# A change to a kernel

A Trainium2 kernel in raw Bass. Each change is traced through the code before it is run; then its result is given, and at the end why.

## The inputs

From the reference program:

~~~python
kernel_name = 'mk_macaron_d1_jaxref_r8_d0baf5'
~~~

The reference program's inputs, by name, type and shape:

~~~text
L0_attn_x: float32 [4, 1024, 128]
L0_attn_w_q12: float32 [128, 256]
L0_attn_w_k12: float32 [128, 256]
L0_attn_w_v: float32 [128, 128]
L0_attn_lambda_q1: float32 [128]
L0_attn_lambda_k1: float32 [128]
L0_attn_lambda_q2: float32 [128]
L0_attn_lambda_k2: float32 [128]
L0_ffn_Wr: float32 [8, 128]
L0_ffn_br: float32 [8]
L0_ffn_W1: float32 [8, 512, 128]
L0_ffn_b1: float32 [8, 512]
L0_ffn_W2: float32 [8, 128, 512]
L0_ffn_b2: float32 [8, 128]
L0_ffn_gamma: float32 [128]
L0_ffn_beta: float32 [128]
~~~

## The kernel

This version passes the check below. Parts that the changes do not touch are left out, as marked.

~~~python
import concourse.bass as bass
from concourse import mybir
from contextlib import ExitStack
F32 = mybir.dt.float32
F32R = mybir.dt.float32r
I32 = mybir.dt.int32
ALU = mybir.AluOpType
ACT = mybir.ActivationFunctionType
AX_X = mybir.AxisListType.X
PE, DVE, ACTE = mybir.EngineType.PE, mybir.EngineType.DVE, mybir.EngineType.Activation
P = 128
class Steps:
# ... lines 13 to 18 left out
def macaron_kernel(nc, x_in, w_q12, w_k12, w_v, lq1, lk1, lq2, lk2, Wr, br, W1, b1, W2, b2, gamma, beta, out):
    BATCHES, S, D = x_in.shape
    E, F, _ = W1.shape
    TB = S // P
# ... lines 23 to 25 left out
    PAIRS = 2 * TB
    GB = BATCHES // 2
    GN = GB * S
# ... lines 29 to 43 left out
    with ctx:
        def sb(name, cols, dt=F32, parts=P):
            return ctx.enter_context(nc.sbuf_tensor(name, [parts, cols], dt))
        def sem(name):
            return ctx.enter_context(nc.semaphore(name))
        banks = ctx.enter_context(nc.psum_tensor("banks", [P, 8 * 512], F32))
        def bank(i, a=0, b=512):
            return banks[:, i * 512 + a:i * 512 + b]
# ... lines 52 to 81 left out
        GT = GN // P
# ... lines 83 to 91 left out
        sum_r = sb("sum_r", TB * D)
        xnTh, xnTl = sb("xnTh", S, F32R), sb("xnTl", S, F32R)
        xh, xl = xnTh[:, 0:2 * P], xnTl[:, 0:2 * P]
        tgtT = sum_r
# ... lines 96 to 98 left out
        p1 = [scratch[:, i * S:(i + 1) * S] for i in range(3)]
        p2 = [scratch[:, (3 + i) * S:(4 + i) * S] for i in range(2)]
# ... lines 101 to 109 left out
        zb = sb("zb", PAIRS * D)
# ... lines 111 to 114 left out
        cmp1, after, found = zb[:, 0:E * GT], lent(PAIRS * E), lent(PAIRS)
# ... lines 116 to 120 left out
        zs = [zb, scratch[:, free:free + PAIRS * D], scratch[:, free + PAIRS * D:free + 2 * PAIRS * D], scratch[:, 0:PAIRS * D]]
        free += 2 * PAIRS * D
        sums = [sum_r] + [scratch[:, free + i * TB * D:free + (i + 1) * TB * D] for i in range(BATCHES - 1)]
        nb = sb("nb", 2 * TB)
        l1, l2 = sb("l1", TB), sb("l2", TB)
# ... lines 126 to 128 left out
        (router_loaded, router_ready, w_loaded, small_loaded, masks_made, pool_step, dve_step, wT_ps, w_half, w1_sb, w2_sb, wr_ps,
         lam_in, lam_ps, lam_exp, ln_stats, ln_rstd, rows_ready, rows_copied, tgtT_ps, tgtT_sb, logits_ps, lg_read,
         gap_ready, gap_exp, cnt_ready, prefix_ps, slots_ready, table_ready, pads_sent,
         xT_ps, xh_ready, xl_ready, h_ps, h_sb, hT_ps, hT_sb, y_ps, y_sb,
         z_used, xn_ready, xnT_ps, xnTh_sb, xnTl_sb, qkT_ps, qkT_sb, M_ps, M_sb, xm_ps, xmh_sb, xml_sb,
         s_ps, nb_ready, p_ready, diff_ready, dT_ps, dT_sb, oT_ps, oT_sb, o_ps, values_added, beta_added,
         ss_ready, so_ready, weighted, token_added, scaled, gained, merged, x_done, stored) = (sem(n) for n in (
            "router_loaded", "router_ready", "w_loaded", "small_loaded", "masks_made", "pool_step", "dve_step", "wT_ps", "w_half",
            "w1_sb", "w2_sb", "wr_ps", "lam_in", "lam_ps", "lam_exp", "ln_stats", "ln_rstd", "rows_ready",
            "rows_copied", "tgtT_ps", "tgtT_sb", "logits_ps", "lg_read", "gap_ready", "gap_exp", "cnt_ready",
            "prefix_ps", "slots_ready", "table_ready", "pads_sent", "xT_ps", "xh_ready",
            "xl_ready", "h_ps", "h_sb", "hT_ps", "hT_sb", "y_ps", "y_sb", "z_used", "xn_ready",
            "xnT_ps", "xnTh_sb", "xnTl_sb", "qkT_ps", "qkT_sb", "M_ps", "M_sb", "xm_ps", "xmh_sb", "xml_sb",
            "s_ps", "nb_ready", "p_ready", "diff_ready", "dT_ps", "dT_sb", "oT_ps", "oT_sb", "o_ps",
            "values_added", "beta_added", "ss_ready", "so_ready", "weighted", "token_added", "scaled", "gained", "merged", "x_done", "stored"))
# ... lines 144 to 182 left out
        def expert_offset(eng, table, step, s):
            _, values = nc.values_load_multi_w_load_instructions(
                table[0:1, s:s + 1], engines=[eng], min_val=0, max_val=(E - 1) * step,
                skip_runtime_bounds_check_because="VectorE clamps the table to the last expert")
            return values[0]
        def sent(T, r):
            return 16 * -(-(T - r) // RING)
        def y_gone(T):
            r = T % RING
            return (y_written[r], sent(T, r)) if T - RING < SLOTS else (y_sent[r], sent(T, r) - sent(SLOTS, r))
        N_SMALL = 10
        GROUPS = TB // QG
        Y_BEHIND = 12
        FIND_AT = (8, GSLOTS + 1)
        GATHER_AT = GSLOTS + 1
        MERGE_AT = GATHER_AT + 9
        MERGING = dict(zip(range(6), [1] * 6)) | {9: 2, 10: 2, 11: 2, 12: 1, 13: 2, 14: 2, 16: 1, 17: 1, 18: 1, 19: 1, 20: 2, 21: 2, 22: 1}
        STATS_AT, TURN_AT = 1, 9
# ... lines 201 to 206 stand in the diff
            eng.sem_inc(went_by, 1)
        block = ctx.enter_context(nc.Block())
        @block.sync
        def _(sp):
            for b in range(BATCHES):
                sp.dma_start(x[:, b * TB * D:(b + 1) * TB * D], x_v[b]).then_inc(x_loaded[b], 16)
            sp.dma_start(raw1.rearrange("f (g d) -> f g d", d=D), W1.rearrange("e (c f) d -> f (e c) d", f=P)).then_inc(w_loaded, 16)
            sp.dma_start(raw2.rearrange("d (e f) -> d e f", e=E), W2.rearrange("e d f -> d e f")).then_inc(w_loaded, 16)
            sp.dma_start(qkw[:, 0:2 * D], w_q12).then_inc(small_loaded, 16)
            sp.dma_start(qkw[:, 2 * D:4 * D], w_k12).then_inc(small_loaded, 16)
            sp.dma_start(wv[:, :], w_v).then_inc(small_loaded, 16)
            for i, l in enumerate((lq1, lk1, lq2, lk2)):
# ... lines 219 to 228 left out
            def group_ready(p, g):
                sp.wait_ge(table_ready, 2 * p + g + 1)
                sp.wait_ge(pads_sent, 16 * (2 + E * (2 * p + g + 1)))
                for par in range(2):
                    sp.wait_ge(rows_sent[par], 16 * PAIRS * (2 * p + g + 1))
# ... lines 234 to 268 left out
            sp.wait_ge(dT_ps, TB * BATCHES)
            for s in range(SLOTS):
# ... lines 271 to 277 left out
                if s == GSLOTS + 10:
                    all_sent(0)
                    for b in range(GB):
                        sp.dma_start(zs[b][:, :], results_v[b]).then_inc(zs_loaded[b], 16)
            all_sent(1)
            for b in range(GB, BATCHES):
# ... lines 284 to 289 left out
        def _(pool):
# ... lines 291 to 311 left out
            def rstd(n):
                wait_apart(pool, (ln_stats, n + 1))
                steps.then(pool.tensor_scalar(rs[n % LN], mv[n % LN][:, :, 1], EPS, 0.0, ALU.add, ALU.add))
                steps.then(pool.tensor_tensor(rs[n % LN], rs[n % LN], nhalf[:, :], ALU.pow))
                steps.then(pool.tensor_tensor(nm[n % LN], mv[n % LN][:, :, 0], rs[n % LN], ALU.mult))
                pool.tensor_scalar(nm[n % LN], nm[n % LN], -1.0, 0.0, ALU.mult, ALU.add).then_inc(ln_rstd, 1)
# ... lines 318 to 321 left out
            def scatter(p, b, pieces=range(2 * TB)):
                if pieces[0] == 0:
                    wait_apart(pool, (slots_ready, BATCHES * p + b + 1), (rows_copied, BATCHES * p + b + 1))
                for i in pieces:
                    j, k = i // 2, i % 2
                    pool.indirect_dma_start(rows[b // GB], bass.IndirectOffsetOnAxis(slot_v[:, b, j, k:k + 1], 0),
                                            rows_of(p, b)[:, j, k, :], None).then_inc(rows_sent[b % 2], 16)
            def gather(b, pieces):
                for i in pieces:
                    j, k = i // 2, i % 2
                    if i == 0:
                        wait_apart(pool, (found_rows, b + 1))
                    if i % TB == 0 and b:
                        wait_apart(pool, (z_used, 2 * b + i // TB - 1))
                    pool.indirect_dma_start(zb[:, i * D:(i + 1) * D], None, yrows[b // GB],
                                            bass.IndirectOffsetOnAxis(slot[:, b * PAIRS + i:b * PAIRS + i + 1], 0)).then_inc(z_loaded[i // TB], 16)
# ... lines 338 to 347 left out
            def value_scale(b, g):
                pool.wait_ge(ss_ready, GROUPS * b + g + 1)
                part = slice(g * QG, (g + 1) * QG)
                steps.then(pool.tensor_scalar(so[:, part], ss[:, part], OUT_GAIN / D, OUT_GAIN * EPS, ALU.mult, ALU.add))
                steps.then(pool.tensor_tensor(so[:, part], so[:, part], nhalf[:, 0:QG], ALU.pow))
                pool.tensor_tensor(so[:, part], so[:, part], r1[:, part], ALU.mult).then_inc(so_ready, 1)
            def merge_add(b):
                pool.wait_ge(scaled, b)
                rb = sum_r[:, :].rearrange("p (j d) -> p j d", j=TB)
# ... lines 357 to 359 left out
                pool.tensor_tensor(xb, xb, sum_r[:, :], ALU.add).then_inc(merged, 1)
# ... lines 361 to 363 left out
            def gain(b):
                pool.wait_ge(scaled, BATCHES + b)
                rb = sums[b][:, :].rearrange("p (j d) -> p j d", j=TB)
                pool.tensor_tensor(rb, rb, gammab[:, :].unsqueeze(1).broadcast_to([P, TB, D]), ALU.mult).then_inc(gained, 1)
            for b in range(BATCHES):
                rstd(b)
            for b in range(GB):
                scatter(0, b)
            for s in range(SLOTS):
                wait_apart(pool, (y_sb, s + 1))
                if s < 2 * PAIRS:
                    scatter(0, GB + s // PAIRS, range(s % PAIRS, s % PAIRS + 1))
                if 2 * PAIRS <= s < 2 * PAIRS + BATCHES:
                    add_beta(0, s - 2 * PAIRS)
                if s == GATHER_AT:
                    all_written(0)
                if GATHER_AT <= s < GATHER_AT + 2 * PAIRS:
                    i = s - GATHER_AT
                    gather(i // PAIRS, range(i % PAIRS, i % PAIRS + 1))
                if s in (MERGE_AT + 12, MERGE_AT + 22):
                    rstd(BATCHES + (s - MERGE_AT - 12) // 10)
# ... lines 385 to 416 stand in the diff
                    i = s - PLACED_AT
                    scatter(1, BATCHES - 1, range(i, i + 1))
                if s in (GSLOTS + 1, GSLOTS + 2, GSLOTS + 3, GSLOTS + 4):
                    add_beta(1, s - GSLOTS - 1)
                if s in (LAST_AT + 4, LAST_AT + 8):
                    add_tokens((s - LAST_AT) // 4 - 1)
                if s in (LAST_AT + 15, LAST_AT + 25):
                    rstd(4 * BATCHES + (s - LAST_AT - 15) // 10)
                if s in (LAST_AT + 19, LAST_AT + 29):
                    gain((s - LAST_AT - 19) // 10)
            for b in range(GB, BATCHES):
                add_tokens(b)
            rstd(4 * BATCHES + 2)
            rstd(4 * BATCHES + 3)
            gain(2)
        @block.scalar
        def _(act):
# ... lines 434 to 442 left out
            def normalise(dst, src, n, tiles=range(TB)):
                act.wait_ge(ln_rstd, n + 1)
                for j in tiles:
                    ins = act.activation(dst(j), src[:, j * D:(j + 1) * D], ACT.Identity, scale=rs[n % LN][:, j:j + 1], bias=nm[n % LN][:, j:j + 1])
                return ins
            def make_rows(p, b, n, tiles=range(TB)):
                if p:
                    act.wait_ge(rows_sent[b % 2], 16 * PAIRS * (BATCHES // 2 + b // 2))
                ins = normalise(lambda j: rows_of(p, b)[:, j, 0, 0:D], x[:, b * TB * D:(b + 1) * TB * D], n, tiles)
                if tiles[-1] == TB - 1:
                    ins.then_inc(rows_ready, 1)
            def make_xn(b, n, tiles=range(TB)):
                ins = normalise(lambda j: xn[b % 2][:, j * D:(j + 1) * D], x[:, b * TB * D:(b + 1) * TB * D], n, tiles)
                if tiles[-1] == TB - 1:
                    ins.then_inc(xn_ready, 1)
            def copy_rows(p, b):
                act.wait_ge(rows_ready, BATCHES * p + b + 1)
                rb = rows_of(p, b)[:, :, 0, 0:D]
                act.activation(rows_of(p, b)[:, :, 1, 0:D], rb, ACT.Copy)
                act.activation(tgt[:, b * TB * D:(b + 1) * TB * D].rearrange("p (j d) -> p j d", j=TB), rb, ACT.Copy).then_inc(rows_copied, 1)
            def copy_tgtT(a, i):
                act.wait_ge(tgtT_ps, 2 * a + i + 1)
                act.activation(tgtT[:, i * 512:(i + 1) * 512], bank(rows_bank(a)), ACT.Copy).then_inc(tgtT_sb, 1)
            def gap(a):
                act.wait_ge(gap_ready, a + 1)
                act.activation(ex[:, :], ex[:, :], ACT.Exp).then_inc(gap_exp, 1)
# ... lines 469 to 479 left out
            def relu_last(p, s):
# ... lines 481 to 486 left out
                act.activation(hT[:, k * F + c * P:k * F + (c + 1) * P], hT_at(k, c), ACT.Relu,
                               bias=biases[:, c:][:, bass.ds(at, 1)], scale=1.0).then_inc(h_rest, 1)
# ... lines 489 to 495 left out
            def copy_xnT(b):
                act.wait_ge(xnT_ps, b + 1)
                act.activation(xnTh[:, :], banks[:, 4 * 512:6 * 512], ACT.Copy).then_inc(xnTh_sb, 1)
            def copy_xm(b):
                for m in range(4):
                    act.wait_ge(xm_ps, 4 * b + m + 1)
                    act.activation(xmh[:, m * 512:(m + 1) * 512], bank(m), ACT.Copy).then_inc(xmh_sb, 1)
            def dT_copy(b, i):
                act.wait_ge(dT_ps, TB * b + i + 1)
                if b and i % QG == 0:
                    act.wait_ge(oT_ps, GROUPS * (b - 1) + i // QG + 1)
                act.activation(dT[i // QG].rearrange("p (k q) -> p k q", k=TB)[:, :, (i % QG) * P:(i % QG + 1) * P],
                               banks[:, 4 * 512:6 * 512].rearrange("p (k q) -> p k q", k=TB), ACT.Copy).then_inc(dT_sb, 1)
            def o_copy(b, g):
                act.wait_ge(oT_ps, GROUPS * b + g + 1)
                act.activation(oT[g], bank(6), ACT.Copy).then_inc(oT_sb, 1)
            def squares(b, g):
                act.wait_ge(o_ps, GROUPS * b + g + 1)
                for q in range(QG):
                    i = g * QG + q
                    ins = act.activation(oT[g][:, q * D:(q + 1) * D], bank(o_bank(b, g), q * P, (q + 1) * P), ACT.Square,
# ... lines 517 to 568 stand in the diff
                for j in tiles:
                    c = (f * TB + j) * 2
                    ins = act.activation(sums[f][:, j * D:(j + 1) * D], zs[f][:, 2 * j * D:(2 * j + 1) * D], ACT.Copy, scale=wts[:, c:c + 1])
                if tiles[-1] == TB - 1:
                    ins.then_inc(weighted, 1)
            def rescale(f, tiles):
                ins = normalise(lambda j: sums[f][:, j * D:(j + 1) * D], sums[f], 4 * BATCHES + f, tiles)
                if tiles[-1] == TB - 1:
                    ins.then_inc(scaled, 1)
            def turned_rows(p, b, n):
                make_rows(p, b, n)
                for i in range(2):
                    copy_tgtT(BATCHES * p + b, i)
                copy_rows(p, b)
# ... lines 583 to 585 left out
            for b in range(BATCHES):
                turned_rows(0, b, b)
                gap(b)
                if b == 0:
                    weights(range(E))
                if b == 1:
                    act.wait_ge(lam_ps, 1)
                    act.activation(lame[:, :], bank(5, 0, 2), ACT.Exp).then_inc(lam_exp, 1)
            n = BATCHES + 1
            act.wait_ge(table_ready, 2)
            for s in range(-2, SLOTS):
                step(0, s)
                if MERGE_AT + 25 <= s < MERGE_AT + 29:
                    j = 2 * (s - MERGE_AT - 25)
                    make_xn(0, n, range(j, j + 2))
            copy_xnT(0)
            copy_xm(0)
# ... lines 603 to 606 left out
            dT_copy(b, TB - 1)
            o_copy(b, 1)
            squares(b, 1)
            for s in range(-2, SLOTS):
                step(1, s)
                if s in (STATS_AT + 6, STATS_AT + 7):
                    j = 4 * (s - STATS_AT - 6)
                    make_rows(1, b, n, range(j, j + 4))
                if s in (TURN_AT, TURN_AT + 2):
                    copy_tgtT(a, (s - TURN_AT) // 2)
                if s == TURN_AT + 3:
                    copy_rows(1, b)
                if s == CHOOSE_AT + 3:
                    gap(a)
                if s == GSLOTS - 1:
                    act.wait_ge(table_ready, 4)
                for f in range(GB):
# ... lines 624 to 626 left out
                    scale = s - LAST_AT - 18 - 10 * f
                    if 0 <= scale < 2:
                        rescale(f, range(4 * scale, 4 * scale + 4))
            for f in range(GB, BATCHES):
# ... lines 631 to 633 left out
        def _(pe):
# ... lines 635 to 657 left out
            def turn_rows(a, i):
                pe.wait_ge(rows_ready, a + 1)
                if i:
                    pe.wait_ge(tgtT_sb, 2 * a + 1)
                elif a:
                    pe.wait_ge(tgtT_sb, 2 * a)
                    if rows_bank(a) == 7:
                        pe.wait_ge(slots_ready, a)
                for j in range(4):
                    ins = pe.transpose(bank(rows_bank(a), j * P, (j + 1) * P), rows_of(*divmod(a, BATCHES))[:, 4 * i + j, 0, 0:D], ident[:, :])
                ins.then_inc(tgtT_ps, 1)
            def logits(a):
                pe.wait_ge(tgtT_sb, 2 * a + 2)
                if a:
                    pe.wait_ge(slots_ready, a)
                lo = bank(7, 0, G).rearrange("p (e t) -> p e t", e=E)
                for j in range(TB):
                    ins = pe.matmul(lo[:, :, j], tgtT[:, j * P:(j + 1) * P], wrT[:, :], start=True, stop=True)
# ... lines 676 to 681 stand in the diff
                r = T % RING
                pe.wait_ge(xt_loaded[r], 16 * (T // RING + 1))
                if T:
                    pe.wait_ge(xl_ready, T)
                pe.transpose(bank(0, 0, P), xt_v[:, r, 0:D], ident[:, :]).then_inc(xT_ps, 1)
            def first(T, at):
                k = T % 2
                pe.wait_ge(xl_ready, T + 1)
                if T >= 2:
                    pe.wait_ge(h_sb, T - 1)
                three(bank(2 + k), xh[:, k * P:(k + 1) * P], xl[:, k * P:(k + 1) * P],
                      w1h[:, bass.ds(at, F)], w1l[:, bass.ds(at, F)]).then_inc(h_ps, 1)
            def turn_h(T):
# ... lines 695 to 727 left out
                if b:
                    pe.wait_ge(dT_sb, TB * b - 2)
                for t in range(TB):
                    ins = pe.transpose(bank(4 + t // 4, (t % 4) * P, (t % 4 + 1) * P), xn[b % 2][:, t * D:(t + 1) * D], ident[:, :])
                ins.then_inc(xnT_ps, 1)
            def multiply_M(b):
                pe.wait_ge(xnTh_sb, b + 1)
                pe.wait_ge(xnTl_sb, b + 1)
                for m in range(4):
                    if b:
                        pe.wait_ge(p_ready, 2 * TB * b - 1 + m // 2)
                    c, h = slice((m // 2) * D, (m // 2 + 1) * D), slice((m % 2) * 512, (m % 2 + 1) * 512)
                    three(bank(m), Mh[:, c], Ml[:, c], xnTh[:, h], xnTl[:, h]).then_inc(xm_ps, 1)
            def scores(b, i):
                for m in range(2):
# ... lines 743 to 748 stand in the diff
            def turn(b, i):
                t = TB * b + i
# ... lines 751 to 756 stand in the diff
            def values(b, g, half):
                if half == 0:
                    pe.wait_ge(dT_sb, TB * b + (g + 1) * QG)
                    if GROUPS * b + g:
                        pe.wait_ge(values_added, GROUPS * b + g)
                for k in range(half * TB // 2, (half + 1) * TB // 2):
                    ins = pe.matmul(bank(6), xn[b % 2][:, k * D:(k + 1) * D], dT[g][:, k * QG * P:(k + 1) * QG * P],
                                    start=(k == 0), stop=(k == TB - 1))
                if half:
                    ins.then_inc(oT_ps, 1)
            def multiply_Wv(b, g):
                pe.wait_ge(oT_sb, GROUPS * b + g + 1)
                if o_bank(b, g) == 7:
                    pe.wait_ge(slots_ready, BATCHES + b)
                for q in range(QG):
                    ins = pe.matmul(bank(o_bank(b, g), q * P, (q + 1) * P), oT[g][:, q * P:(q + 1) * P], wv[:, :], start=True, stop=True)
                ins.then_inc(o_ps, 1)
# ... lines 774 to 808 stand in the diff
            for i in range(2):
                turn_rows(0, i)
            for b in range(BATCHES):
                logits(b)
                prefix(b)
                if b == 0:
                    weights(range(E))
                if b == 1:
                    pe.wait_ge(lam_in, 1)
                    pe.matmul(bank(5, 0, 2), ones[:, :], lamp[:, :], start=True, stop=True).then_inc(lam_ps, 1)
                    pe.wait_ge(small_loaded, 16 * N_SMALL)
                    for m in range(4):
                        ins = pe.transpose(bank(4, m * D, (m + 1) * D), qkw[:, m * D:(m + 1) * D], ident[:, :])
                    ins.then_inc(qkT_ps, 1)
                if b + 1 < BATCHES:
                    for i in range(2):
                        turn_rows(b + 1, i)
# ... lines 826 to 838 left out
            multiply_M(0)
# ... lines 840 to 842 left out
            turn(b, TB - 1)
            for half in range(2):
                values(b, 1, half)
# ... lines 846 to 848 left out
            for s in range(-2, SLOTS + 1):
                if s in (TURN_AT, TURN_AT + 2):
                    turn_rows(a, (s - TURN_AT) // 2)
# ... lines 852 to 854 left out
                if s == TURN_AT + 3:
                    logits(a)
                if s == CHOOSE_AT + 3:
                    prefix(a)
        @block.vector
        def _(dve):
# ... lines 861 to 882 left out
            def linked(ins):
                ins.then_inc(dve_step, 1)
                steps.n += 1
                wait_apart(dve, (dve_step, steps.n))
            def tile_stats(st, src, tiles=range(TB)):
                for j in tiles:
# ... lines 889 to 896 left out
            def sum_tile(j):
                return sum_r[:, j * D:(j + 1) * D]
            def x_stats(b, n):
                if n:
                    dve.wait_ge(ln_stats, n)
                linked(tile_stats(st_x, x_tile(b)))
                batch_stats(st_x, n)
            def read_logits(a):
                dve.wait_ge(logits_ps, a + 1)
                dve.tensor_tensor(by_expert(lg), bank(7, 0, G).rearrange("p (e t) -> p e t", e=E), over_tiles(brb), ALU.add).then_inc(lg_read, 1)
            def choose(a):
                dve.wait_ge(lg_read, a + 1)
                for m, oh in ((m1, oh1), (m2, oh2)):
                    steps.then(dve.tensor_reduce(m[:, :], by_tile(lg), AX_X, ALU.max))
                    steps.then(dve.tensor_tensor(by_tile(eq), by_tile(lg), over_experts(m), ALU.is_equal))
                    yield
                    steps.then(dve.tensor_tensor(eq[:, :], eq[:, :], first[:, :], ALU.mult))
                    steps.then(dve.tensor_reduce(kk[:, :], by_tile(eq), AX_X, ALU.max))
                    yield
                    steps.then(dve.tensor_tensor(by_tile(oh), by_tile(eq), over_experts(kk), ALU.is_equal))
                    if oh is oh1:
                        steps.then(dve.scalar_tensor_tensor(lg[:, :], oh1[:, :], -3.0e38, lg[:, :], ALU.mult, ALU.add))
                        yield
                dve.tensor_tensor(cnt[:, :], oh1[:, :], oh2[:, :], ALU.add).then_inc(cnt_ready, 1)
                dve.tensor_tensor(ex[:, :], m2[:, :], m1[:, :], ALU.subtract).then_inc(gap_ready, 1)
                yield
            def place(a, b):
                par, p = b % 2, a // BATCHES
                if p:
                    dve.wait_ge(rows_sent[par], 16 * PAIRS * (a // 2))
# ... lines 927 to 943 left out
                sf = slotf[:, b * PAIRS:(b + 1) * PAIRS]
                sv = sf.rearrange("p (t k) -> p t k", k=2)
                for k, oh in enumerate((oh1, oh2)):
# ... lines 947 to 949 left out
                dve.tensor_copy(slot[:, b * PAIRS:(b + 1) * PAIRS], sf).then_inc(slots_ready, 1)
                yield
            def at_once(pieces):
                for _ in pieces:
                    pass
            def route(p, b):
                read_logits(BATCHES * p + b)
                at_once(choose(BATCHES * p + b))
                at_once(place(BATCHES * p + b, b))
            def table(g):
# ... lines 960 to 987 left out
            def find(b):
                mine = slotf[:, b * PAIRS:(b + 1) * PAIRS]
                past = after.rearrange("p (i e) -> p i e", e=E)[:, :, 1:E]
                steps.then(dve.tensor_tensor(past, mine.unsqueeze(2).broadcast_to([P, PAIRS, E - 1]),
                                             base[:, 1:E].unsqueeze(1).broadcast_to([P, PAIRS, E - 1]), ALU.is_ge))
                yield
                g = b // GB
                steps.then(dve.tensor_tensor(past, past, shift[:, g * E:(g + 1) * E - 1].unsqueeze(1).broadcast_to([P, PAIRS, E - 1]), ALU.mult))
# ... lines 996 to 998 left out
                dve.wait_ge(rows_sent[b % 2], 16 * PAIRS * (b // GB + 1))
                dve.tensor_tensor(slot[:, b * PAIRS:(b + 1) * PAIRS], found[:, :], mine, ALU.add).then_inc(found_rows, 1)
# ... lines 1001 to 1034 left out
            def first_result(b, tiles, z, r):
                for j in tiles:
# ... lines 1037 to 1039 left out
            def second_result(b, tiles, z, r):
                for j in tiles:
# ... lines 1042 to 1044 left out
            def merge_tiles(b, tiles):
                h = tiles[0] * 2 // TB
                dve.wait_ge(z_loaded[h], 16 * TB * (b + 1))
                steps.then(first_result(b, tiles, zb, sum_r))
                second_result(b, tiles, zb, sum_r).then_inc(z_used, 1)
                dve.wait_ge(z_used, 2 * b + h + 1)
                return tile_stats(st_r, sum_tile, tiles)
            def center(n, r, tiles=range(TB)):
                dve.wait_ge(ln_stats, n + 1)
                for j in tiles:
# ... lines 1055 to 1057 left out
            def add_centered(b, n, r, tiles=range(TB)):
                dve.wait_ge(ln_rstd, n + 1)
                for j in tiles:
# ... lines 1061 to 1063 left out
            def first_merge(n):
                pairs = [range(j, j + 2) for j in range(0, TB, 2)]
                for h in range(2):
                    half = pairs[h * len(pairs) // 2:(h + 1) * len(pairs) // 2]
                    dve.wait_ge(z_loaded[h], 16 * TB)
                    for t in half:
                        steps.then(first_result(0, t, zb, sum_r))
                        yield
                    for t in half:
                        ins = second_result(0, t, zb, sum_r)
# ... lines 1074 to 1077 left out
                    for t in half:
                        ins = tile_stats(st_r, sum_tile, t)
                        if t is pairs[-1]:
                            linked(ins)
# ... lines 1082 to 1084 left out
                for t in pairs:
                    center(n, sum_r, t)
                    yield
                dve.wait_ge(beta_added, 1)
                for t in pairs:
                    steps.then(add_centered(0, n, sum_r, t))
                    yield
                for t in pairs:
                    ins = tile_stats(st_x, x_tile(0), t)
                    if t is pairs[-1]:
                        linked(ins)
# ... lines 1096 to 1098 left out
            def last_route(n):
                b, a = BATCHES - 1, 2 * BATCHES - 1
                add_values(b, 1)
                yield
                for t in (range(0, TB // 2), range(TB // 2, TB)):
                    ins = tile_stats(st_x, x_tile(b), t)
                    if t[-1] == TB - 1:
                        linked(ins)
# ... lines 1107 to 1109 left out
            def last_sums(b, n):
# ... lines 1111 to 1116 left out
                for t in pairs:
                    ins = tile_stats(st_r, lambda j: sums[b][:, j * D:(j + 1) * D], t)
                    if t is pairs[-1]:
                        linked(ins)
# ... lines 1121 to 1132 left out
            def xnT_rest(b):
                dve.wait_ge(xnTh_sb, b + 1)
                dve.tensor_tensor(xnTl[:, :], banks[:, 4 * 512:6 * 512], xnTh[:, :].bitcast(F32), ALU.subtract).then_inc(xnTl_sb, 1)
            def xm_rest(b):
                for m in range(4):
                    h = slice(m * 512, (m + 1) * 512)
                    dve.wait_ge(xmh_sb, 4 * b + m + 1)
                    dve.tensor_tensor(xml[:, h], bank(m), xmh[:, h].bitcast(F32), ALU.subtract).then_inc(xml_sb, 1)
            def add_values(b, g):
                dve.wait_ge(so_ready, GROUPS * b + g + 1)
                for q in range(QG):
                    i = g * QG + q
                    xi = x_tile(b)(i)
                    ins = dve.scalar_tensor_tensor(xi, bank(o_bank(b, g), q * P, (q + 1) * P), so[:, i:i + 1], xi, ALU.mult, ALU.add)
                ins.then_inc(values_added, 1)
                dve.wait_ge(values_added, GROUPS * b + g + 1)
            def attention(b, n):
                def maxima(i):
                    for m in range(2):
                        c = slice(2 * i + m, 2 * i + m + 1)
                        dve.wait_ge(s_ps, 2 * (TB * b + i) + m + 1)
                        dve.tensor_reduce(nb[:, c], banks[:, 2 * m * 512:(2 * m + 2) * 512], AX_X, ALU.max, negate=True).then_inc(nb_ready, 1)
                def difference(i):
                    c = slice(i, i + 1)
                    dve.wait_ge(p_ready, 2 * (TB * b + i) + 2)
                    if i % QG == QG - 1:
                        dve.reciprocal(r1[:, i - QG + 1:i + 1], l1[:, i - QG + 1:i + 1])
                    steps.then(dve.reciprocal(r2[:, c], l2[:, c]))
                    steps.then(dve.tensor_scalar(cc[:, c], l1[:, c], r2[:, c], nlam[:, 0:1], ALU.mult, ALU.mult))
                    pp = p1[(TB * b + i) % 3]
                    dve.scalar_tensor_tensor(pp, p2[i % 2], cc[:, c], pp, ALU.mult, ALU.add).then_inc(diff_ready, 1)
                last, after = b > 0, b < BATCHES - 1
# ... lines 1165 to 1200 stand in the diff
                x_stats(b, b)
            router_weights()
            for b in range(2, BATCHES):
                dve.wait_ge(x_loaded[b], 16)
                x_stats(b, b)
            for b in range(BATCHES):
                route(0, b)
                if b == 0:
                    small_weights()
                    weights(range(E))
                if b == 1:
                    at_once(table(0))
                    minus_lambda()
                    dve.wait_ge(qkT_ps, 1)
                    dve.tensor_copy(qkwT[:, :], bank(4)).then_inc(qkT_sb, 1)
            at_once(table(1))
# ... lines 1217 to 1222 left out
            for s in range(-2, SLOTS + 1):
                step(0, s)
                for g in range(GB):
                    if FIND_AT[g] <= s < FIND_AT[g] + 4 * GB:
                        next(finding[GB * g + (s - FIND_AT[g]) // 4])
                for _ in range(MERGING.get(s - MERGE_AT, 0)):
                    next(merging, None)
            at_once(merging)
            xnT_rest(0)
# ... lines 1232 to 1237 left out
            choosing, placing, tabling = choose(a), place(a, BATCHES - 1), table(1)
            ending = [last_sums(b, n + 1 + b) for b in range(BATCHES)]
            adding = [last_add(b) for b in range(BATCHES)]
            for s in range(-2, SLOTS + 1):
# ... lines 1242 to 1244 left out
                if s == TURN_AT + 3:
                    read_logits(a)
# ... lines 1247 to 1254 left out
                for f in range(GB):
# ... lines 1256 to 1259 left out
            for f in range(GB):
                at_once(adding[f])
            at_once(ending[2])
            at_once(ending[3])
            center(n + BATCHES, sums[BATCHES - 1])
            at_once(adding[2])
# ... lines 1266 to 1271 left out
def kernel(**inputs):
# ... lines 1273 to 1282 left out
    for i, (shape, dtype) in enumerate(_OUTS):
# ... lines 1284 to 1288 left out
~~~

## The check

Each version is built for the chip and then run in the instruction-level simulator with its race detector on. The run must end, and the outputs must be finite and agree with the reference within bounds. A version can fail by a data race, a semaphore race, a deadlock, NaN or inf, wrong values, a read of memory that it has not written, or a refusal by the build. The simulator fills memory that was never written with NaN and refuses most reads of bytes that still belong to an earlier tile.

## Change 1, to the kernel above

~~~diff
--- before.py
+++ after.py
@@ -201,6 +201,10 @@
         CHOOSE_AT = TURN_AT + 4
         PLACED_AT = CHOOSE_AT + 7
         LAST_AT = GSLOTS + 6
+        def halves_of(tiles):
+            return range(tiles * TB // 2, (tiles + 1) * TB // 2)
+        def choose_tile(b):
+            return 0 if b == BATCHES - 1 else 2
         def wait_apart(eng, *waits):
             for sem, v in waits:
                 eng.wait_ge(sem, v)
@@ -385,32 +389,35 @@
             all_written(1)
             n = BATCHES + 2
             for b in range(BATCHES):
-                if b > 1:
-                    scatter(1, b - 2, range(TB))
-                if b < BATCHES - 1:
+                last, after = b > 0, b < BATCHES - 1
+                if b == BATCHES - 1:
+                    scatter(1, b - 3, range(10, PAIRS))
+                if after:
                     rstd(n)
                     n += 1
+                if last:
+                    value_scale(b - 1, 1)
+                    rstd(n)
+                    n += 1
+                if after:
                     merge_add(b + 1)
-                if b:
-                    value_scale(b - 1, 1)
-                if b < 2:
-                    gather(b + 2, range(TB))
-                if b > 1:
-                    scatter(1, b - 2, range(TB, 2 * TB))
-                for _ in range((b > 0) + (b < BATCHES - 1)):
+                    if b < 2:
+                        gather(b + 2, range(4))
                     rstd(n)
                     n += 1
                 if b < 2:
-                    gather(b + 2, range(TB, 2 * TB))
+                    gather(b + 2, range(4, PAIRS))
+                if b == 2:
+                    scatter(1, b - 2, range(10))
+                if b == BATCHES - 1:
+                    scatter(1, b - 2)
                 value_scale(b, 0)
-            scatter(1, BATCHES - 2, range(6))
             value_scale(BATCHES - 1, 1)
             assert n == 4 * BATCHES - 1
             for s in range(SLOTS):
                 send(s)
-                if s % 2 and s < 20:
-                    i = 6 + s // 2
-                    scatter(1, BATCHES - 2, range(i, i + 1))
+                if s < PAIRS:
+                    scatter(1, BATCHES - 2, range(s, s + 1))
                 if s == STATS_AT + 3:
                     rstd(n)
                 if PLACED_AT <= s < PLACED_AT + 2 * TB:
@@ -517,52 +524,63 @@
                                          scale=r1[:, i:i + 1], accum_out=ss[:, i:i + 1])
                 ins.then_inc(ss_ready, 1)
             def attention(b, n):
-                def probabilities(i):
+                def probabilities(i, m):
                     t = TB * b + i
-                    for m, (pp, ll) in enumerate(((p1[t % 3], l1), (p2[t % 2], l2))):
-                        act.wait_ge(nb_ready, 2 * t + m + 1)
-                        if m == 0 and t >= 3:
-                            act.wait_ge(dT_ps, t - 2)
-                        if m == 1 and t >= 2:
-                            act.wait_ge(diff_ready, t - 1)
-                        act.activation(pp, banks[:, 2 * m * 512:(2 * m + 2) * 512], ACT.Exp,
-                                       bias=nb[:, 2 * i + m:2 * i + m + 1], scale=1.0,
-                                       accum_out=ll[:, i:i + 1]).then_inc(p_ready, 1)
+                    pp, ll = ((p1[t % 3], l1), (p2[t % 2], l2))[m]
+                    act.wait_ge(nb_ready, 2 * t + m + 1)
+                    if m == 0 and t >= 3:
+                        act.wait_ge(dT_ps, t - 2)
+                    if m == 1 and t >= 2:
+                        act.wait_ge(diff_ready, t - 1)
+                    act.activation(pp, banks[:, 2 * m * 512:(2 * m + 2) * 512], ACT.Exp,
+                                   bias=nb[:, 2 * i + m:2 * i + m + 1], scale=1.0,
+                                   accum_out=ll[:, i:i + 1]).then_inc(p_ready, 1)
                 last, after = b > 0, b < BATCHES - 1
                 a = BATCHES + b - 1
                 for i in range(TB):
                     if b == 0 and i == 0:
                         for r in range(RING):
                             act.wait_ge(y_written[r], sent(SLOTS, r))
-                    probabilities(i)
+                    if last and i == 2:
+                        o_copy(b - 1, 1)
+                    if i == TB - 1:
+                        if last:
+                            copy_tgtT(a, 0)
+                        o_copy(b, 0)
+                        dT_copy(b, i - 2)
+                        if after:
+                            make_xn(b + 1, n + after + last, halves_of(1))
+                    probabilities(i, 0)
+                    if after and i == TB - 1:
+                        copy_xnT(b + 1)
+                    probabilities(i, 1)
                     if last and i == 0:
                         dT_copy(b - 1, TB - 1)
                     if last and i == 2:
-                        o_copy(b - 1, 1)
-                    if after and i == 2:
-                        normalise(lambda j: sum_r[:, j * D:(j + 1) * D], sum_r, n).then_inc(scaled, 1)
-                    if last and i == 3:
                         squares(b - 1, 1)
-                    if i >= 2:
+                    if 2 <= i < TB - 1:
                         dT_copy(b, i - 2)
-                    if last and i == 5:
-                        make_rows(1, b - 1, n + after)
+                    if b > 1 and i == 1:
+                        copy_rows(1, b - 2)
+                    if b > 1 and i == choose_tile(b) + 1:
+                        gap(a - 1)
+                    if after and i in (2, 3):
+                        ins = normalise(lambda j: sum_r[:, j * D:(j + 1) * D], sum_r, n, halves_of(i - 2))
+                        if i == 3:
+                            ins.then_inc(scaled, 1)
+                    if last and i in (4, 5):
+                        make_rows(1, b - 1, n + after, halves_of(i - 4))
                     if after and i == 6:
-                        make_xn(b + 1, n + after + last)
-                    if last and i == 6:
-                        copy_tgtT(a, 0)
+                        make_xn(b + 1, n + after + last, halves_of(0))
+                if after:
+                    copy_xm(b + 1)
+                squares(b, 0)
                 if last:
                     copy_tgtT(a, 1)
-                o_copy(b, 0)
-                if after:
-                    copy_xnT(b + 1)
-                squares(b, 0)
                 dT_copy(b, TB - 2)
-                if after:
-                    copy_xm(b + 1)
-                if last:
+                if b == BATCHES - 1:
+                    copy_rows(1, b - 1)
                     gap(a)
-                    copy_rows(1, b - 1)
                 return n + 2 * after + last
             def weigh(f, tiles):
                 act.wait_ge(zs_loaded[f], 16)
@@ -676,6 +694,7 @@
                 ins.then_inc(logits_ps, 1)
             def prefix(a):
                 pe.wait_ge(cnt_ready, a + 1)
+                pe.wait_ge(lg_read, a + 1)
                 pe.matmul(bank(7, 0, G), upper[:, :], cnt[:, :], start=True, stop=True)
                 pe.matmul(bank(7, G, 2 * G), ones[:, :], cnt[:, :], start=True, stop=True).then_inc(prefix_ps, 1)
             def turn_x(T):
@@ -743,6 +762,9 @@
                     if i:
                         pe.wait_ge(p_ready, 2 * (TB * b + i) + m - 1)
                     for h in range(2):
+                        if i == 0:
+                            pe.wait_ge(xmh_sb, 4 * b + 2 * m + h + 1)
+                            pe.wait_ge(xml_sb, 4 * b + 2 * m + h + 1)
                         c, k = slice(m * S + i * P, m * S + (i + 1) * P), slice(h * 512, (h + 1) * 512)
                         ins = three(bank(2 * m + h), xmh[:, c], xml[:, c], xnTh[:, k], xnTl[:, k])
                     ins.then_inc(s_ps, 1)
@@ -751,6 +773,9 @@
                 pe.wait_ge(diff_ready, t + 1)
                 if t:
                     pe.wait_ge(dT_sb, t)
+                if i == TB - 2 and b < BATCHES - 1:
+                    pe.wait_ge(xnTh_sb, b + 2)
+                    pe.wait_ge(xnTl_sb, b + 2)
                 for k in range(TB):
                     ins = pe.transpose(bank(4 + k // 4, (k % 4) * P, (k % 4 + 1) * P), p1[t % 3][:, k * P:(k + 1) * P], ident[:, :])
                 ins.then_inc(dT_ps, 1)
@@ -774,35 +799,38 @@
             def attention(b):
                 last, after = b > 0, b < BATCHES - 1
                 a = BATCHES + b - 1
-                pe.wait_ge(xmh_sb, 4 * b + 4)
-                pe.wait_ge(xml_sb, 4 * b + 4)
                 for i in range(TB):
+                    if i == TB - 1:
+                        turn(b, i - 2)
                     scores(b, i)
+                    if b > 1 and i == 0:
+                        logits(a - 1)
                     if last and i == 0:
                         turn(b - 1, TB - 1)
-                    if last and i in (1, 2):
-                        values(b - 1, 1, i - 1)
-                    if last and i == 3:
+                    if last and i == 1:
+                        values(b - 1, 1, 0)
+                        values(b - 1, 1, 1)
+                    if last and i == 2:
                         multiply_Wv(b - 1, 1)
-                    if i >= 2:
+                    if b > 1 and i == choose_tile(b) + 1:
+                        prefix(a - 1)
+                    if 2 <= i < TB - 1:
                         turn(b, i - 2)
-                    if last and i in (6, 7):
-                        turn_rows(a, i - 6)
-                    if i in (6, 7):
-                        values(b, 0, i - 6)
-                if last:
-                    logits(a)
+                    if i == 6:
+                        values(b, 0, 0)
+                        values(b, 0, 1)
+                    if last and i == 6:
+                        turn_rows(a, 0)
                 if after:
                     turn_xn(b + 1)
+                if last:
+                    turn_rows(a, 1)
                 multiply_Wv(b, 0)
                 if after:
-                    pe.wait_ge(xnTh_sb, b + 2)
-                    pe.wait_ge(xnTl_sb, b + 2)
+                    multiply_M(b + 1)
                 turn(b, TB - 2)
-                if after:
-                    multiply_M(b + 1)
-                if last:
-                    pe.wait_ge(lg_read, a + 1)
+                if b == BATCHES - 1:
+                    logits(a)
                     prefix(a)
             router_weights()
             pe.wait_ge(router_ready, 1)
@@ -1165,36 +1193,42 @@
                 a = BATCHES + b - 1
                 for i in range(TB):
                     maxima(i)
+                    if after and i == TB - 1:
+                        xnT_rest(b + 1)
                     if i:
                         difference(i - 1)
+                    if b > 1 and i == 0:
+                        read_logits(a - 1)
+                    if last and i == 0:
+                        add_values(b - 1, 0)
                     if after and i == 0:
-                        merge_tiles(b + 1, range(TB // 2))
+                        merge_tiles(b + 1, halves_of(0))
                     if after and i == 1:
-                        linked(merge_tiles(b + 1, range(TB // 2, TB)))
+                        linked(merge_tiles(b + 1, halves_of(1)))
                         batch_stats(st_r, n)
                         n += 1
-                    if last and i == 4:
+                    if b > 1 and i == choose_tile(b):
+                        at_once(choose(a - 1))
+                    if last and i == 3:
                         add_values(b - 1, 1)
                         x_stats(b - 1, n)
                         n += 1
+                    if b > 1 and i == choose_tile(b) + 2:
+                        at_once(place(a - 1, b - 2))
+                    if b == BATCHES - 1 and i == 4:
+                        at_once(table(0))
                     if after and i == 5:
                         dve.wait_ge(merged, b + 1)
                         x_stats(b + 1, n)
                         n += 1
-                difference(TB - 1)
-                if last:
-                    read_logits(a)
-                if after:
-                    xnT_rest(b + 1)
-                if last:
-                    at_once(choose(a))
                 if after:
                     xm_rest(b + 1)
-                add_values(b, 0)
-                if last:
+                difference(TB - 1)
+                if b == BATCHES - 1:
+                    read_logits(a)
+                    at_once(choose(a))
+                    add_values(b, 0)
                     at_once(place(a, b - 1))
-                if b == GB:
-                    at_once(table(0))
                 return n
             for b in range(2):
                 dve.wait_ge(x_loaded[b], 16)
~~~

### Trace

1. Hunks in order.
 - New `halves_of` and `choose_tile` (0 for b=3, else 2).
 - Pool: order of `scatter`, `gather`, `value_scale`, `rstd`; `scatter(1, 2)` spread over s<16.
 - ACT: `probabilities(i, m)` split; `copy_xnT`, `copy_xm`, `copy_tgtT`, `make_xn`, `gap`, `copy_rows` moved.
 - PE: `prefix` gains `lg_read`; `scores` takes per-bank `xmh_sb`/`xml_sb` waits; `turn` gains `xnTh_sb`/`xnTl_sb` waits; `logits`/`prefix` of batches 0 and 1 move into the following attention.
 - DVE: `add_values(b,0)`, `choose`, `place`, `table(0)`, `xnT_rest` moved.
 - Shapes: S=1024, TB=8, PAIRS=16 and QG=4 (a group fills one 512-column bank), so GROUPS=2; BATCHES=4 follows from `x_in.shape`.

2. Helpers: `halves_of(0)`=0..3, `halves_of(1)`=4..7; `merge_tiles` gets h=0 and h=1; `tiles[-1] == TB - 1` fires only in the second half, so one `xn_ready` and one `rows_ready` per batch. The Pool's new local `after` is local to that function and leaves the DVE's `after` buffer alone.

3. Stats numbering. DVE, b=1: merge n (i=1), `x_stats(0)` n+1 (i=3), `x_stats(2)` n+2 (i=5, after `merged`). Pool: `rstd(n)`, `value_scale(0,1)`, `rstd(n+1)`, `merge_add(2)`, `rstd(n+2)`. ACT uses n, `n + after`, `n + after + last`. For b=0 there are two, for b=3 one. The orders agree. Could `rs[n % LN]` be overwritten early? LN is left out; for these attention stats even two slots would do: n+2 follows `scaled`→`merge_add`→`merged`, after the reads of n, and n+3 follows the next attention's first merge, after `make_rows`.

4. tgtT is `sum_r`. Does `merge_tiles(3, ...)` in b=2 overwrite tgtT of a=4 before the delayed `logits(4)`? DVE at i=0 runs `read_logits(a - 1)`, waiting `logits_ps` 5, before `merge_tiles`. The other way, `copy_tgtT(5,0)` at i=7 against `merge_add(3)`: ACT has passed `make_xn(3, ..)` at i=6, which needs `ln_rstd` from stats that waited `merged`. Both directions are ordered. For b=3, `turn_rows(6,0)` follows `logits(5)` on PE, and matmuls complete in program order as the Trainium skill's TensorE page states, so `tgtT_ps` covers that read.

5. Banks 4 and 5. PE at i=7: `turn(b,5)`, `scores(b,7)`, then `turn_xn(b+1)`, waiting `dT_sb` 8(b+1)-2 = 8b+6. ACT runs `dT_copy(b,5)` at the start of i=7, giving that count. `turn(b,6)` then waits `xnTh_sb` and `xnTl_sb` b+2, so ACT and DVE reads are finished. `xnT_rest` waits `xnTh_sb`, so the two readers never overlap. The rewrite of xnTh follows `scores(b,7)` through `xnT_ps`.

6. Is there a cycle at i=7? ACT: `copy_tgtT(a,0)` needs `turn_rows(a,0)` (PE i=6); `o_copy(b,0)` needs `values` (PE i=6); `dT_copy(b,5)` needs `turn(b,5)`, which needs `difference(5)` (DVE i=6). Then `probabilities(7,0)` needs `maxima(7)`; `copy_xnT` needs `turn_xn`, which does not need tile 7's probabilities. DVE: `maxima(7)`, `xnT_rest`, `difference(6)`. `probabilities(7,1)` needs `diff_ready` t-1 = 8b+6, already given by `difference(5)`. No cycle.

7. End of b<3. PE: `turn_rows(a,1)` (tgtT_sb 2a+1, given), `multiply_Wv(b,0)` (oT_sb given), `multiply_M` (p_ready 16b+15, then 16b+16), `turn(b,6)`. ACT: `copy_xm`, `squares`, `copy_tgtT(a,1)`, `dT_copy(b,6)`. DVE: `xm_rest`, `difference(7)`. Each wait names something earlier on its peer.

8. Scores at i=0: the removed waits were `xmh_sb`/`xml_sb` 4b+4. Now bank 2m+h waits 4b+2m+h+1 for both: 4b+1 for bank 0, 4b+4 for bank 3. The read chunk at i=0 is chunk 2m, covered by h=0; later tiles come after all four waits. Each bank is freed by its own copy and rest.

9. Delayed route, b=2: `logits(4)` at PE i=0 (tgtT_sb 10, slots_ready 4), `read_logits`, `choose(4)` DVE i=2, `prefix(4)` PE i=3 after `scores(3)`, `gap(4)` ACT i=3, `place(4,0)` DVE i=4, `turn_rows(5,0)` PE i=6 wanting at most slots_ready 5. b=3: choose i=0, prefix and gap i=1, place(5,1) i=2, `table(0)` i=4, after both places. `place(6,2)` wants rows_sent[0] 16·16·3, met by `scatter(1,0)` whose last six pieces open the Pool's b=3.

10. `multiply_Wv(b-1,1)` at PE i=2 waits `slots_ready, BATCHES + b` if its bank is 7. In b=2 that would be 5, needing `place(4)`, which needs the later `prefix(4)` on PE: a hang if `o_bank(1,1)` is 7. The body of `o_bank` is left out, so the printed lines do not establish it. `values` waits `values_added` for every group before rewriting bank 6, which fits outputs generally in bank 6. For (3,1) the count is 7, given by `place(6)`; for (2,1) it is 6, given by b=3 i=2.

11. `add_values(b,0)` moved to the next i=0: so_ready 2b+1 comes from the Pool's `value_scale(b,0)`, closing b. `values(b,1,0)` at the next PE i=1 waits `values_added` 2b+1, so bank 6 is safe. `r1[0:4]` is rewritten at `difference(3)`, after that. b=3 does it at the end, before `values(3,1,..)`.

12. p1 and xn reuse: `probabilities(i,0)` keeps dT_ps t-2, and `make_xn(b+1)` at i=6 follows `o_copy(b-1,1)`, which saw `values(b-1,1)` end. `scores` of the next batch follow `multiply_M`'s p_ready waits.

13. Pool: `gather(2, range(4))` wants z_used 3, given by the first half of `merge_tiles(1)`; piece 8 wants 4. `scatter(1,0)` in b=2 wants slots_ready 5 and rows_copied 5 (`copy_rows(1,0)` ACT b=2 i=1); `scatter(1,1)` wants 6 and 6. `scatter(1,2)` begins at s=0 with 7 and 7, ending at s=15, before PLACED_AT=20. `table(0)` may use zb through `cmp1`; the last merge from zb is in b=2, so zb is idle at b=3 i=4. The rest of `table` is left out.

14. Weighing: no printed line gives a race, cycle or stale read. The riskiest new access is the merge into `sum_r` in b=2 over tgtT, closed by `read_logits(a - 1)` ahead of it. The open point is `o_bank(1,1)`. The forecast is that the version passes, with a hang as the residual risk.

Verdict before the run: it passes the check (chance of passing: 73 in 100).

### Result

The version passed the check. It also gave the right result on a Trainium2 chip.

## Why change 1 passed

A near version failed with a data race:

~~~text
PsumBankConflict: PSUM bank conflict (core 0): PE WRITE(banks) and the earlier Activation READ(banks) both use PSUM bank 1, partitions 0-31, and nothing orders them: the earlier instruction is Activation instruction #318 and engine PE is only synchronized with Activation instructions through #317.
Prior Instruction I-6464 : ACT Activation wait:S[xm_ps]>=2 out=[dt.float32r@xmh_set+512:[[2048, 128], [1, 512]]] in=[dt.float32@banks_set+512:[[4096, 128], [1, 512]], 0, 1, 0] func=ActivationFunctionType.Copy  update:S[xmh_sb]++1
[cut]
~~~

From that version to this one:

~~~diff
--- before.py
+++ after.py
@@ -760,9 +760,10 @@
             def scores(b, i):
                 for m in range(2):
-                    pe.wait_ge(xmh_sb, 4 * b + 2 * m + 2 * i // TB + 1)
-                    pe.wait_ge(xml_sb, 4 * b + 2 * m + 2 * i // TB + 1)
                     if i:
                         pe.wait_ge(p_ready, 2 * (TB * b + i) + m - 1)
                     for h in range(2):
+                        if i == 0:
+                            pe.wait_ge(xmh_sb, 4 * b + 2 * m + h + 1)
+                            pe.wait_ge(xml_sb, 4 * b + 2 * m + h + 1)
                         c, k = slice(m * S + i * P, m * S + (i + 1) * P), slice(h * 512, (h + 1) * 512)
                         ins = three(bank(2 * m + h), xmh[:, c], xml[:, c], xnTh[:, k], xnTl[:, k])
~~~

`scores(b, 0)` is the fragile place. The change drops PE's wait for all four `copy_xm` pieces, although `three(bank(2 * m + h), ...)` overwrites the banks that ACT and DVE are still reading. What keeps it right is the wait inside the `h` loop, `pe.wait_ge(xmh_sb, 4 * b + 2 * m + h + 1)`, with its `xml_sb` twin. For b=0 the counts are 1, 2, 3 and 4 for banks 0 to 3, so each bank is written only after both of its readers finish. Later tiles follow in PE order.

The near version waited once per `m`, on `4 * b + 2 * m + 2 * i // TB + 1`. At i=0 that is 1 for m=0, yet h=1 then writes bank 1, whose ACT read brings `xmh_sb` to 2. The message shows that pair: the earlier read is the Activation waiting on `S[xm_ps]>=2`, number 318, while PE is synchronized only through 317. The message cuts off PE's instruction, so its identity as this `three` is likely.

The deciding rule comes from the Trainium skill's PSUM page and is matched by the message: different engines using one bank and partition quadrant must be ordered by semaphore. The same page records that such collisions raise an error on the chip.

The trace in hindsight. The forecast was right. Step 8 decided it: it checked the new waits bank by bank, `4b+2m+h+1`, and found the chunk read at i=0 covered by h=0. The near version also covered that chunk; what it lacked was the count for banks 1 and 3, which h=1 writes. Step 10 rested on the left-out body of `o_bank`, and its remark that outputs are generally in bank 6 was a guess. The pass settles that doubt: with bank 7 for (1,1), PE would have waited for `slots_ready` 5 before issuing `prefix(4)`, a hang. The unseen part of `table` in step 13 is settled only as far as the run shows. Step 14 named the `sum_r` merge as riskiest, while the near run points to `scores`.

To carry over. When one wait for a whole set of PSUM banks is split into finer waits, check for each bank written that the count covers that bank's last reader on every other engine, not only the operand chunk being read.
